# A change to a kernel

A Trainium2 kernel in Tile. Each change is traced through the code before it is run; then its result is given, and at the end why.

## The inputs

From the reference program:

~~~python
kernel_name = 'mk_decoder_preln_d4_seqx_r8_669df8'
~~~

The reference program's inputs, by name, type and shape:

~~~text
x: float32 [8, 128, 256]
ctx_1024: float32 [8, 128, 128]
fside_BxSx2_0: float32 [8, 128, 2]
mask_BxS2_bf1: bool [8, 128]
L0_attn_Wq: float32 [256, 256]
L0_attn_bq: float32 [256]
L0_attn_Wk: float32 [256, 256]
L0_attn_bk: float32 [256]
L0_attn_Wv: float32 [256, 256]
L0_attn_bv: float32 [256]
L0_attn_Wp: float32 [256, 256]
L0_attn_bp: float32 [256]
L0_xattn_Wq: float32 [256, 256]
L0_xattn_Wkv: float32 [128, 512]
L0_xattn_Wout: float32 [256, 256]
L0_xattn_bout: float32 [256]
L0_ffn_gate_w: float32 [1024, 256]
L0_ffn_gate_b: float32 [1024]
L0_ffn_val_w: float32 [1024, 256]
L0_ffn_val_b: float32 [1024]
L0_ffn_out_w: float32 [256, 1024]
L0_ffn_out_b: float32 [256]
L1_attn_W_q: float32 [256, 256]
L1_attn_W_kv: float32 [256, 256]
L1_attn_W_o: float32 [256, 256]
L1_xattn_Wq: float32 [256, 2048]
L1_xattn_Wk: float32 [128, 2048]
L1_xattn_Wv: float32 [128, 2048]
L1_xattn_Wo: float32 [2048, 256]
L1_xattn_gq: float32 [128]
L1_xattn_gk: float32 [128]
L1_ffn_w_gate: float32 [256, 8]
L1_ffn_w1: float32 [8, 256, 512]
L1_ffn_w3: float32 [8, 256, 512]
L1_ffn_w2: float32 [8, 512, 256]
L2_attn_w_qkv: float32 [256, 768]
L2_attn_w_out: float32 [256, 256]
L2_attn_decay_param: float32 [16]
L2_xattn_Wq: float32 [256, 256]
L2_xattn_bq: float32 [256]
L2_xattn_Wk: float32 [128, 256]
L2_xattn_bk: float32 [256]
L2_xattn_Wv: float32 [128, 256]
L2_xattn_bv: float32 [256]
L2_xattn_Wkv_dca: float32 [128, 512]
L2_xattn_bkv_dca: float32 [512]
L2_xattn_qn_w: float32 [16]
L2_xattn_qn_b: float32 [16]
L2_xattn_kn_w: float32 [16]
L2_xattn_kn_b: float32 [16]
L2_xattn_kn_dca_w: float32 [16]
L2_xattn_kn_dca_b: float32 [16]
L2_xattn_Wo: float32 [256, 256]
L2_xattn_bo: float32 [256]
L2_ffn_W_base: float32 [256, 256]
L2_ffn_b_base: float32 [256]
L2_ffn_A_s: float32 [256, 16]
L2_ffn_B_s: float32 [16, 256]
L2_ffn_A_r: float32 [6, 256, 16]
L2_ffn_B_r: float32 [6, 16, 256]
L2_ffn_W_router: float32 [256, 6]
L2_ffn_b_router: float32 [6]
L3_attn_W_in: float32 [256, 8512]
L3_attn_conv_w: float32 [4352, 4]
L3_attn_conv_b: float32 [4352]
L3_attn_A: float32 [64]
L3_attn_D: float32 [64]
L3_attn_dt_bias: float32 [64]
L3_attn_norm_w: float32 [4096]
L3_attn_W_out: float32 [4096, 256]
L3_xattn_Wq: float32 [256, 2048]
L3_xattn_Wk: float32 [128, 1024]
L3_xattn_Wv: float32 [128, 1024]
L3_xattn_Wo: float32 [2048, 256]
L3_ffn_down_w: float32 [256, 128]
L3_ffn_down_b: float32 [128]
L3_ffn_up_w: float32 [128, 256]
L3_ffn_up_b: float32 [256]
L3_ffn_router_w: float32 [256, 8]
L3_ffn_router_b: float32 [8]
L3_ffn_shared_w1: float32 [128, 128]
L3_ffn_shared_b1: float32 [128]
L3_ffn_shared_w2: float32 [128, 128]
L3_ffn_shared_b2: float32 [128]
L3_ffn_core_w: float32 [256, 256]
L3_ffn_core_b: float32 [256]
L3_ffn_e0_w1: float32 [128, 128]
L3_ffn_e0_b1: float32 [128]
L3_ffn_e0_w2: float32 [128, 128]
L3_ffn_e0_b2: float32 [128]
L3_ffn_e1_w1: float32 [128, 256]
L3_ffn_e1_b1: float32 [256]
L3_ffn_e1_w2: float32 [256, 128]
L3_ffn_e1_b2: float32 [128]
L3_ffn_e2_w1: float32 [128, 384]
L3_ffn_e2_b1: float32 [384]
L3_ffn_e2_w2: float32 [384, 128]
L3_ffn_e2_b2: float32 [128]
L3_ffn_e3_w1: float32 [128, 512]
L3_ffn_e3_b1: float32 [512]
L3_ffn_e3_w2: float32 [512, 128]
L3_ffn_e3_b2: float32 [128]
L3_ffn_e4_w1: float32 [128, 128]
L3_ffn_e4_b1: float32 [128]
L3_ffn_e4_w2: float32 [128, 128]
L3_ffn_e4_b2: float32 [128]
L3_ffn_e5_w1: float32 [128, 256]
L3_ffn_e5_b1: float32 [256]
L3_ffn_e5_w2: float32 [256, 128]
L3_ffn_e5_b2: float32 [128]
L3_ffn_e6_w1: float32 [128, 384]
L3_ffn_e6_b1: float32 [384]
L3_ffn_e6_w2: float32 [384, 128]
L3_ffn_e6_b2: float32 [128]
L3_ffn_e7_w1: float32 [128, 512]
L3_ffn_e7_b1: float32 [512]
L3_ffn_e7_w2: float32 [512, 128]
L3_ffn_e7_b2: float32 [128]
~~~

## The kernel

This version passes the check below. Parts that the changes do not touch are left out, as marked.

~~~python
from contextlib import ExitStack
from itertools import groupby
import concourse.bass as bass
import concourse.tile as tile
from concourse import mybir
from concourse._compat import with_exitstack
F32 = mybir.dt.float32
BF16 = mybir.dt.bfloat16
U8 = mybir.dt.uint8
U32 = mybir.dt.uint32
I32 = mybir.dt.int32
AF = mybir.ActivationFunctionType
ALU = mybir.AluOpType
AX = mybir.AxisListType
P = 128
B = 8
S = 128
D = 256
NC = D // P
T = B * S
# ... lines 21 to 27 left out
C_ID, C_LE, C_GT, C_CAUS, C_BO16, C_ONES = 0, 128, 256, 384, 512, 640
C_HM16, C_HM8, C_IOTA, C_COST, C_FREQ, C_NST = 768, 776, 792, 800, 808, 812
# ... lines 30 to 34 left out
def mm(nc, out, pairs):
    for i, (lhsT, rhs) in enumerate(pairs):
        nc.tensor.matmul(out, lhsT, rhs, start=(i == 0), stop=(i == len(pairs) - 1))
class Ctx:
# ... lines 39 to 51 left out
    def mmt(self, shape=(P, 512), dtype=F32):
        return self.psum(shape, dtype, "mm", 4)
    def trt(self, shape=(P, 4, P), dtype=F32):
        return self.psum(shape, dtype, "tr", 2)
    def ot(self, shape=(P, D)):
        return self.psum(shape, F32, "o", 2)
    def pot(self):
        return self.psum((P, 4, P), F32, "po", 1)
    def banks(self, scores=None):
# ... lines 61 to 63 left out
        self.ps = self.bank.enter_context(
            self.tc.tile_pool(name=f"ps{self.turn}", bufs=2, space=bass.MemoryType.PSUM, reuse_waits="tile")
# ... lines 66 to 68 left out
    def weights(self, pack, rows=None):
# ... lines 70 to 81 left out
    def exp_table(self, keep=True):
        ins = self.nc.scalar.preload_act_table_set("natural_log_exp_and_others")
        if keep:
            self.tc.keep_in_program_order(ins)
# ... lines 86 to 89 left out
        nc.scalar.activation(out, t, AF.Exp, scale=-0.5)
# ... lines 91 to 97 left out
    def norm(self, bias=None):
        nc, x = self.nc, self.x
        stats = self.sm.tile([P, B, 6], F32, name="ln_stats")
        mv = self.sm.tile([P, B, 2], F32, name="ln_mv")
        rstd = self.sm.tile([P, B], F32, name="ln_rstd")
        for b in range(B):
            nc.vector.bn_stats(stats[:, b, :], x[:, b, :])
            nc.vector.bn_aggr(mv[:, b, :], stats[:, b, :])
        var = self.sm.tile([P, B], F32, name="ln_var")
        nc.vector.tensor_scalar(var, mv[:, :, 1], 1e-05, None, ALU.add)
        self.exp_table()
        self.rsqrt(rstd, var)
        xn = self.xp.tile([P, B, D], F32, name="xn", bufs=1)
        xnT = self.xp.tile([P, NC, T], F32, name="xnT", bufs=1)
        for b in range(B):
            nc.vector.tensor_scalar(
                xn[:, b, :], x[:, b, :], mv[:, b, 0:1], rstd[:, b : b + 1], ALU.subtract, ALU.mult
            )
            if bias is not None:
                nc.gpsimd.tensor_tensor(x[:, b, :], x[:, b, :], bias, ALU.add)
        for g in range(2):
            for c in range(NC):
                pt = self.trt()
                for j in range(4):
                    nc.tensor.transpose(pt[:, j, :], xn[:, 4 * g + j, c * P : (c + 1) * P], self.ident)
                self.evac(xnT[:, c, g * 512 : (g + 1) * 512], pt.rearrange("p j t -> p (j t)"))
        return xn, xnT
    def add_x(self, b, y):
        self.nc.vector.tensor_tensor(self.x[:, b, :], y, self.x[:, b, :], ALU.add)
def tok(b):
    return slice(b * S, (b + 1) * S)
def scores(k, psc, q, kb):
    for r in range(4):
        rows = slice(32 * r, 32 * r + 32)
# ... lines 132 to 138 left out
        pt = k.trt()
# ... lines 140 to 142 left out
def l0_attn(k):
# ... lines 144 to 148 left out
    _, xnT = k.norm(bp)
    H, HD = 16, 16
    with k.tc.tile_pool(name="l0a", bufs=2) as wk_:
        qT = wk_.tile([P, NC, T], F32, name="qT", bufs=1)
# ... lines 153 to 160 left out
        for g in range(2):
            ts_ = slice(g * 512, (g + 1) * 512)
            for o in range(NC):
                pm = k.mmt()
                mm(nc, pm, [(wq[:, c, o * P : (o + 1) * P], xnT[:, c, ts_]) for c in range(NC)])
                nc.scalar.activation(qT[:, o, ts_], pm, AF.Identity, bias=bq[:, o : o + 1])
                pm = k.mmt()
# ... lines 168 to 174 left out
        for b in range(B):
            pv = k.ot()
            mm(nc, pv, [(xnT[:, c, tok(b)], wv[:, c, :]) for c in range(NC)])
            for o in range(NC):
                cs = slice(o * P, (o + 1) * P)
# ... lines 180 to 187 left out
        S_, PO, OS, PB, OB, PY = {}, {}, {}, {}, {}, {}
# ... lines 189 to 216 left out
        def divided(b):
            pb = PB[b].rearrange("p g (r e) -> p g r e", e=32)
            rec = k.sm.tile([P, 4, 4], F32, name="rec")
            nc.vector.reciprocal(rec, pb[:, :, :, HD])
            ob = OB[b] = wk_.tile([P, NC, 4, 2, HD], F32, name="ob")
            for o in range(NC):
                js = slice(2 * o, 2 * o + 2)
                nc.vector.tensor_tensor(
                    ob[:, o].rearrange("p r j d -> p j r d"),
                    pb[:, js, :, 0:HD],
                    rec[:, js, :].unsqueeze(3).to_broadcast([P, 2, 4, HD]),
                    ALU.mult,
                )
        def project(b):
            ov = OB[b].rearrange("p o r j d -> p (o r j d)").rearrange("p (t s) -> p s t", s=2)
            py = PY[b] = k.ot()
            mm(nc, py, [(ov[:, s_, :], wp[:, s_, :]) for s_ in range(2)])
# ... lines 234 to 252 left out
        pt = k.trt()
        for r in range(4):
            k.nc.tensor.transpose(pt[:, r, :], src(g)[:, r, :], k.ident)
        out.append(wk_.tile([P, 4, P], F32, name="pT", bufs=5))
# ... lines 257 to 267 left out
def in_step(k, n, *stages):
    with k.tc.manual_schedule():
        for t in range(n + max(lag for lag, _ in stages)):
            for lag, f in stages:
                if 0 <= t - lag < n:
                    f(t - lag)
def l0_xattn(k):
# ... lines 275 to 278 left out
    wo = w[:, 1024:1536].rearrange("p (c n) -> p c n", c=NC)
    _, xnT = k.norm(r[:, 0:256])
    H, HD = 32, 8
    with k.tc.tile_pool(name="l0x", bufs=2) as wk_, ExitStack() as inner:
# ... lines 283 to 301 left out
        qT = wk_.tile([P, NC, T], F32, name="qT", bufs=1)
# ... lines 303 to 328 left out
        for b0 in range(0, B, n):
# ... lines 330 to 339 left out
            ts_ = slice(b0 * S, (b0 + n) * S)
# ... lines 341 to 357 left out
        wk_ = inner.enter_context(k.tc.tile_pool(name="l0xa", bufs=2, reuse_waits="tile"))
        k.banks({"tr": 3, "po": 1})
        SC, PT = {}, {}
        S_, PO, OS, PB, OB, OT, PY = {}, {}, {}, {}, {}, {}, {}
# ... lines 362 to 390 left out
        def values(u):
# ... lines 392 to 395 left out
            for j, pT in enumerate(PT.pop(u)):
                for r in range(4):
                    nc.tensor.matmul(
# ... lines 399 to 403 left out
                        skip_group_check=True,
                    )
        def last(f):
            return lambda u: f(u // NC) if u % NC else None
# ... lines 408 to 411 left out
        def divided(b):
            pb = PB[b].rearrange("p j (r o e) -> p j r o e", r=4, o=NC)
            rec = k.sm.tile([P, 4, 4, NC], F32, name="rec32")
            nc.vector.reciprocal(rec, pb[:, :, :, :, HD])
            ob = OB[b] = wk_.tile([P, NC, 4, 4, HD], F32, name="ob")
            for o in range(NC):
                nc.vector.tensor_tensor(
                    ob[:, o].rearrange("p r j d -> p j r d"),
                    pb[:, :, :, o, 0:HD],
                    rec[:, :, :, o].unsqueeze(3).to_broadcast([P, 4, 4, HD]),
                    ALU.mult,
                )
# ... lines 424 to 430 left out
        def project(b):
            PY[b] = k.ot()
            mm(nc, PY[b], [(OT[b][:, c, :], wo[:, c, :]) for c in range(NC)])
# ... lines 434 to 439 left out
def l0_ffn(k):
# ... lines 441 to 444 left out
    with k.tc.tile_pool(name="l0f", bufs=2) as wk_:
# ... lines 446 to 462 left out
        wo = wb[:, 2, :].rearrange("p (c n) -> p c n", c=8)
        for _ in range(4):
# ... lines 465 to 502 left out
        for b in range(B):
            next(pieces)
            h = wk_.tile([P, FF], F32, name="h")
            for n in range(2):
                cs = slice(n * 512, (n + 1) * 512)
# ... lines 508 to 533 left out
            py = k.ot()
            mm(nc, py, [(hT[:, c, :], wo[:, c, :]) for c in range(8)])
            nc.vector.scalar_tensor_tensor(x[:, b, :], py, gh, x[:, b, :], ALU.mult, ALU.add)
def l1_attn(k):
# ... lines 538 to 541 left out
    H, HD = 16, 16
    with k.tc.tile_pool(name="l1a", bufs=2) as wk_:
# ... lines 544 to 546 left out
        for dst, l, rr in ((wqf, wqn, fwd), (wkf, wkn, fwd), (wof, invT, woT)):
            for o in range(NC):
                pm = k.ot()
                mm(nc, pm, [(l[:, c, o * P : (o + 1) * P], rr[:, c, :]) for c in range(NC)])
                k.evac(dst[:, o, :], pm)
        _, xnT = k.norm()
        G = 4
        for b0 in range(0, B, G):
            qk = []
            for wt, nm in ((wqf, "qf"), (wkf, "kf")):
                f = wk_.tile([P, G, D], F32, name=nm)
                for i in range(G):
                    pm = k.ot()
# ... lines 560 to 570 left out
            q, kv = qk
            cum = wk_.tile([P, G, D], F32, name="cum")
            for i in range(0, G, 2):
                pm = k.mmt()
# ... lines 575 to 590 left out
            for i in range(G):
                zT = wk_.tile([P, NC, P], F32, name="zT")
                turned(k, z[:, i, :], lambda g0, m: zT, NC)
                py = k.ot()
                mm(nc, py, [(zT[:, c, :], wof[:, c, :]) for c in range(NC)])
                k.add_x(b0 + i, py)
def folds(k, pool):
    nc = k.nc
    def tile_(shape, name):
        return pool.tile([P, *shape], F32, name=name, bufs=2)
# ... lines 601 to 613 left out
    for name, to, wv_at, wo_at, kv in (("p4", k.wvo1, 1536, 2048, KV_ALL), ("p10", k.wvo3, 1280, 1536, KV_HALF)):
        n = max(kv) + 1
        for hg in range(4):
# ... lines 617 to 621 left out
            for g in range(2):
                pm = k.mmt((P, 2, D))
# ... lines 624 to 629 left out
    for hg in range(4):
# ... lines 631 to 633 left out
        for c in range(NC):
            pm = k.mmt((P, 4, P))
# ... lines 636 to 641 left out
class Heads:
# ... lines 643 to 645 left out
    def bank(self, tag, shape=(P, 4, P), bufs=1):
        return self.k.ps.tile(list(shape), F32, tag=tag, name="ps_" + tag, bufs=bufs)
    def sbuf(self, name, bufs=1):
# ... lines 649 to 651 left out
        pt = self.bank("tr", bufs=2)
# ... lines 653 to 663 left out
    def output(self, u):
        k = self.k
        b, hg = divmod(u, 4)
        if hg == 0:
            self.po[b] = self.bank("o", (P, D), 2)
        uT = self.uT.pop(u)
        for j in range(4):
            k.nc.tensor.matmul(
                self.po[b], uT[:, j, :], self.wvo[:, 4 * hg + j, :], start=hg + j == 0, stop=hg + j == 6
            )
        if hg == 3:
            k.add_x(b, self.po.pop(b))
def l1_xattn(k):
# ... lines 677 to 682 left out
    with (
        k.tc.tile_pool(name="l1x", bufs=2, reuse_waits="tile") as wk_,
        k.tc.tile_pool(name="l1xw", bufs=1, reuse_waits="tile") as wp,
    ):
# ... lines 687 to 695 left out
        _, xnT = k.norm()
        k.banks()
        h = Heads(k, wk_, wvo)
        Q, K, R, QN, KN, QT, KT, SC = ({} for _ in range(8))
        def queries(u):
            b, hg = divmod(u, 4)
            Q[u] = h.bank("q")
            mm(nc, Q[u], [(xnT[:, c, tok(b)], wq[:, hg, c, :]) for c in range(NC)])
        def keys(u):
            b, hg = divmod(u, 4)
            K[u] = h.bank("k")
            mm(nc, K[u], [(k.ctxT[:, b, :], wkk[:, hg, :])])
# ... lines 708 to 738 left out
        def soften(u):
# ... lines 740 to 745 left out
            sums = k.sm.tile([P, 4], F32, name="sums")
# ... lines 747 to 771 left out
def softmax_small(k, lg, probs):
# ... lines 773 to 776 left out
    nc.vector.tensor_tensor(lg, lg, mx.unsqueeze(2).to_broadcast([P, B, n]), ALU.subtract)
    nc.scalar.activation(lg, lg, AF.Exp)
    nc.vector.tensor_reduce(mx, lg, AX.X, ALU.add)
    nc.vector.reciprocal(mx, mx)
    nc.vector.tensor_tensor(probs, lg, mx.unsqueeze(2).to_broadcast([P, B, n]), ALU.mult)
EXPERTS, CHOICES = 8, 2
BLOCKS = (CHOICES * T + EXPERTS * (P - 1)) // P
# ... lines 784 to 792 left out
def places(k, pool, hots):
    nc = k.nc
    E = EXPERTS
    def small(name, shape, dtype=F32):
        return pool.tile([P, *shape], dtype, name=name, bufs=1)
    m = small("m_to", (B, E))
    nc.vector.tensor_tensor(m, hots[0], hots[1], ALU.add)
    before = small("m_before", (B + 1, E))
# ... lines 801 to 803 left out
    pr = k.ot((P, B * E + E))
    mm(
        nc, pr[:, 0 : B * E],
        [
            (k.c[:, C_LE : C_LE + P], m.rearrange("p b e -> p (b e)")),
# ... lines 809 to 813 left out
    full = small("m_full", (8,))
    nc.vector.tensor_scalar(full, iota, float(P), None, ALU.mult)
    more = small("m_more", (E, 8))
# ... lines 817 to 822 left out
    n = small("m_n", (E,))
    nc.vector.tensor_reduce(n, more, AX.X, ALU.add)
    ends = small("m_ends", (E,))
    ones = k.ones[:, 0:E]
    nc.vector.tensor_tensor_scan(ends, ones, n, 0.0, ALU.mult, ALU.add)
    first = small("m_first", (E,))
    nc.vector.tensor_tensor(first, ends, n, ALU.subtract)
    nc.vector.tensor_scalar(first, first, float(P), -1.0, ALU.mult, ALU.add)
    at = small("m_at", (B, E))
# ... lines 832 to 837 left out
    place = small("m_place", (CHOICES, B))
    for c in range(CHOICES):
        t = small(f"m_t{c}", (B, E))
        nc.vector.tensor_tensor(t, at, hots[c], ALU.mult)
        nc.vector.tensor_reduce(place[:, c, :], t, AX.X, ALU.add)
    idx = small("m_idx", (CHOICES, B), U32)
    nc.vector.tensor_copy(idx, place)
    count = small("m_count", (BLOCKS,))
# ... lines 846 to 848 left out
    past = small("m_past", (BLOCKS, E))
# ... lines 850 to 857 left out
    whose = small("m_whose", (BLOCKS,), I32)
    nc.vector.tensor_copy(whose, count)
    return idx, whose
def l1_ffn(k):
    nc, a = k.nc, k.a
    E, I = EXPERTS, 512
    w1, w3 = k.moe_w or moe_weights(k)
    with k.tc.tile_pool(name="l1f", bufs=2, reuse_waits="tile") as wk_:
# ... lines 866 to 870 left out
        xn, xnT = k.norm()
        pl = k.ot((P, B, 8))
        for b in range(B):
            mm(nc, pl[:, b, :], [(xnT[:, c, tok(b)], wg[:, c, :]) for c in range(NC)])
# ... lines 875 to 882 left out
        for c in range(CHOICES):
            for b in range(B):
# ... lines 885 to 890 left out
                for other in sent:
                    k.tc.declare_no_dep(ins.ins, other.ins, reason="rows go to different places")
                sent.append(ins)
        k.banks()
        XT, H, HT = {}, {}, {}
        def bank(tag, shape, bufs=1):
            return k.ps.tile(list(shape), F32, tag=tag, name="ps_" + tag, bufs=bufs)
        def fetch(i):
# ... lines 899 to 901 left out
            for c in range(NC):
                nc.tensor.transpose(pt[:, c, :], xs[:, c * P : (c + 1) * P], k.ident)
# ... lines 904 to 906 left out
        def up(i):
            at = WH[i] = nc.tensor.value_load(whose[0:1, i : i + 1], min_val=0, max_val=(E - 1) * 1024)
            xT = XT.pop(i)
# ... lines 910 to 917 left out
        def turn(i):
            pt = bank("t", (P, 4, P))
            h = H.pop(i)
            for c in range(4):
                nc.tensor.transpose(pt[:, c, :], h[:, c, :], k.ident)
            HT[i] = wk_.tile([P, 4, P], F32, name="hT")
            nc.scalar.copy(HT[i], pt)
        def down(i):
            at = WH.pop(i)
            hT = HT.pop(i)
            py = bank("y", (P, D))
            mm(nc, py, [(hT[:, c, :], w2[:, bass.ds(at + c * D, D)]) for c in range(4)])
            y = wk_.tile([P, D], F32, name="y")
            nc.vector.tensor_copy(y, py)
            nc.sync.dma_start(k.rows_out[i * P : (i + 1) * P, :], y)
        in_step(k, BLOCKS, (2, turn), (1, up), (0, fetch), (2, down))
        for b in range(B):
            for c in range(CHOICES):
                yg = wk_.tile([P, D], F32, name="yg", bufs=8)
                nc.gpsimd.indirect_dma_start(
                    out=yg,
                    out_offset=None,
                    in_=k.rows_out,
                    in_offset=bass.IndirectOffsetOnAxis(ap=idx[:, c, b : b + 1], axis=0),
                )
                nc.vector.scalar_tensor_tensor(
                    k.x[:, b, :], yg, top[:, b, c : c + 1], k.x[:, b, :], ALU.mult, ALU.add
                )
def l2_attn(k):
    nc, a = k.nc, k.a
    w = k.weights(a["p6"])
# ... lines 949 to 1000 stand in the diff
    wq = w[:, 0:512].rearrange("p (c n) -> p c n", c=NC)
    wm, wd = w[:, 512:1024], w[:, 1024:1536]
    wo = w[:, 1536:2048].rearrange("p (c n) -> p c n", c=NC)
    bkv = w[:, 2048:2560]
    knw, knb = w[:, 2560:2576], w[:, 2576:2592]
    bq, bo, qnw, qnb = r[:, 0:256], r[:, 256:512], r[:, 512:528], r[:, 528:544]
    _, xnT = k.norm(bo)
    H, HD, G = 16, 16, 4
    with k.tc.tile_pool(name="l2x", bufs=2) as wk_, ExitStack() as inner:
        pr = inner.enter_context(k.tc.tile_pool(name="l2xp", bufs=2))
        cm = pr.tile([P, B, S], F32, name="cm", bufs=1)
        cd = pr.tile([P, B, S], F32, name="cd", bufs=1)
        nc.gpsimd.memset(cm, 0.0)
        nc.gpsimd.memset(cd, 0.0)
        nc.gpsimd.tensor_copy(cm[:, :, 0:SM], k.ctxT[:, :, 0:SM])
        nc.gpsimd.tensor_copy(cd[:, :, SM:S], k.ctxT[:, :, SM:S])
        def ln(t, wt, bt):
            n = t.shape[1]
            m = k.sm.tile([P, n], F32, name="hm")
            v = k.sm.tile([P, n], F32, name="hv")
            sq = pr.tile([P, n, HD], F32, name="hsq")
            nc.vector.tensor_reduce(m, t, AX.X, ALU.add)
            nc.vector.tensor_scalar(m, m, 1.0 / HD, None, ALU.mult)
            nc.vector.tensor_tensor(t, t, m.unsqueeze(2).to_broadcast([P, n, HD]), ALU.subtract)
            nc.scalar.activation(sq, t, AF.Square)
            nc.vector.tensor_reduce(v, sq, AX.X, ALU.add)
            nc.scalar.activation(v, v, AF.Sqrt, scale=1.0 / HD, bias=k.eps6)
            nc.vector.reciprocal(v, v)
# ... lines 1029 to 1031 left out
        qT = wk_.tile([P, NC, T], F32, name="qT", bufs=1)
        kb = wk_.tile([P, NC, 2, T], F32, name="kb", bufs=1)
        va = wk_.tile([P, B, H, 2, 32], F32, name="va", bufs=1)
        nc.gpsimd.memset(va, 0.0)
        sides = (k.c[:, C_LE + SM - 1 : C_LE + SM], k.c[:, C_GT + SM - 1 : C_GT + SM])
        for t, side in enumerate(sides):
# ... lines 1038 to 1040 left out
        for b0 in range(0, B, G):
            qs = pr.tile([P, G, D], F32, name="qs")
            ks = pr.tile([P, G, D], F32, name="ks")
            for i in range(G):
                b = b0 + i
                pq = k.ot()
                mm(nc, pq, [(xnT[:, c, tok(b)], wq[:, c, :]) for c in range(NC)])
                nc.vector.tensor_tensor(qs[:, i, :], pq, bq, ALU.add)
                pk = k.mmt((P, H, 2, HD))
# ... lines 1050 to 1056 left out
                for t, side in enumerate(sides):
# ... lines 1058 to 1060 left out
            ts_ = slice(b0 * S, (b0 + G) * S)
            for src, isk in ((qs, False), (ks, True)):
                for c in range(NC):
                    pt = k.trt()
                    for i in range(G):
                        nc.tensor.transpose(pt[:, i, :], src[:, i, c * P : (c + 1) * P], k.ident)
                    pf = pt.rearrange("p j t -> p (j t)")
                    if not isk:
                        k.evac(qT[:, c, ts_], pf)
                        continue
                    nc.scalar.activation(kb[:, c, 0, ts_], pf, AF.Copy, scale=k.m16[:, 0:1])
                    nc.vector.tensor_scalar(kb[:, c, 1, ts_], pf, k.m16[:, 1:2], None, ALU.mult)
        inner.close()
        wk_ = inner.enter_context(k.tc.tile_pool(name="l2xa", bufs=2, reuse_waits="tile"))
        parts = ((0, SM), (SM, S))
        k.banks({"tr": 2, "po": 2})
        SC, PT = {}, {}
        S_, PO, OS, OB, OT, PY = {}, {}, {}, {}, {}, {}
        act, dve = nc.scalar.copy, nc.vector.tensor_copy
        def score(b):
            psc = SC[b] = k.sct()
            for o in range(NC):
                scores(k, lambda r, n: psc[:, r, o * 256 : o * 256 + n], qT[:, o, tok(b)], kb[:, o, :, tok(b)])
            s = S_[b] = wk_.tile([P, 4, 4, P], F32, name="s", bufs=3)
            act(s.rearrange("p r g t -> p (r g t)"), psc.rearrange("p r n -> p (r n)"))
        def less_max(b):
            sv = S_[b].rearrange("p r g t -> p (r g) t")
            mx = k.sm.tile([P, 2, H], F32, name="mx2")
            sc = SC.pop(b).rearrange("p r (g t) -> p (r g) t", t=P)
            for n, (u, e) in enumerate(parts):
                nc.vector.tensor_reduce(mx[:, n, :], sc[:, :, u:e], AX.X, ALU.max)
                nc.gpsimd.tensor_tensor(
                    sv[:, :, u:e], sv[:, :, u:e], mx[:, n, :].unsqueeze(2).to_broadcast([P, H, e - u]), ALU.subtract
                )
        def exp(b):
            sf = S_[b].rearrange("p r g t -> p (r g t)")
            nc.scalar.activation(sf, sf, AF.Exp, scale=HD**-0.5)
        def turn_p(b):
            PT[b] = all_turned(k, wk_, lambda g: S_[b][:, :, g, :], [dve, dve, act, act])
        def values(b):
            PO[b] = [k.pot(), k.pot()]
            for g, pT in enumerate(PT.pop(b)):
# ... lines 1103 to 1113 left out
        def divided(b):
            ob = OB[b] = wk_.tile([P, NC, 2, 2, 2, HD], F32, name="ob")
            for u in range(2):
                pb = back_turned(k, OS[b][u]).rearrange("p g (c t e) -> p (g c) t e", c=2, t=2)
                rec = k.sm.tile([P, 8, 2], F32, name="rec")
                nc.vector.reciprocal(rec, pb[:, :, :, HD])
                w2 = wk_.tile([P, 8, 2, HD], F32, name="w2")
                nc.vector.tensor_tensor(
                    w2, pb[:, :, :, 0:HD], rec.unsqueeze(3).to_broadcast([P, 8, 2, HD]), ALU.mult
                )
                wv = w2.rearrange("p (o j c) t d -> p o j c t d", o=NC, j=2)
                for o in range(NC):
                    nc.gpsimd.tensor_tensor(
                        ob[:, o, u].rearrange("p c j d -> p j c d"), wv[:, o, :, :, 0, :], wv[:, o, :, :, 1, :], ALU.add
                    )
        def turn_out(b):
            OT[b] = wk_.tile([P, NC, P], F32, name="oT")
            pt = k.ot((P, NC, P))
            obf = OB[b].rearrange("p o u c j d -> p o (u c j d)")
            for o in range(NC):
                nc.tensor.transpose(pt[:, o, :], obf[:, o, :], k.ident)
            dve(OT[b], pt)
        def project(b):
            PY[b] = k.ot()
            mm(nc, PY[b], [(OT[b][:, c, :], wo[:, c, :]) for c in range(NC)])
        in_step(
            k, B,
            (4, turn_out), (0, score), (2, turn_p), (0, less_max), (2, values), (4, project),
            (4, lambda b: k.add_x(b, PY[b])), (3, divided), (1, exp), (2, copied),
        )
def l2_ffn(k):
    nc, a = k.nc, k.a
    E, R = 6, 16
# ... lines 1147 to 1154 left out
    _, xnT = k.norm(bb)
    pl = k.ot((P, B, E))
    for b in range(B):
        mm(nc, pl[:, b, :], [(xnT[:, c, tok(b)], wr[:, c, :]) for c in range(NC)])
# ... lines 1159 to 1163 left out
    _, hots = top2(k, probs)
# ... lines 1165 to 1168 left out
    with k.tc.tile_pool(name="l2f", bufs=2) as wk_:
        for b in range(B):
            pu = k.ot((P, 1 + E, R))
            mm(nc, pu, [(xnT[:, c, tok(b)], wa[:, c, :]) for c in range(NC)])
# ... lines 1173 to 1179 left out
            pt = k.trt((N, P))
            nc.tensor.transpose(pt, hw, k.ident)
            hT = wk_.tile([N, P], F32, name="hT")
            k.evac(hT, pt)
            py = k.ot()
            mm(nc, py, [(xnT[:, c, tok(b)], wb[:, c, :]) for c in range(NC)] + [(hT, wB)])
            k.add_x(b, py)
def l3_attn(k):
    nc, a = k.nc, k.a
    H, HD, DI = 64, 64, 4096
    parts = k.tc.dram_tile([3, H, B, S], BF16, name="parts")
    K = 3 + 3 * 2 * B
    with (
        k.tc.tile_pool(name="l3a", bufs=1, reuse_waits="tile") as wk_,
        k.tc.tile_pool(name="l3aw", bufs=1, reuse_waits="tile") as wp,
    ):
        def tile_(shape, name, bufs=1, pool=wk_):
            return pool.tile([P, *shape], F32, name=name, bufs=bufs)
        XZ, WO = {}, {}
        def load(p):
            XZ[p] = tile_([2, NC, 2 * P], "wxz", 3, wp)
            WO[p] = tile_([2, D], "wo", 4, wp)
# ... lines 1202 to 1220 left out
        _, xnT = k.norm()
# ... lines 1222 to 1225 left out
        own = wk_.tile([K, H // 2, S], BF16, name="own")
# ... lines 1227 to 1233 left out
        dt_ = tile_([B, H], "dt")
        k.banks({})
        def bank(tag, bufs=2):
            return k.ps.tile([P, 512], F32, tag=tag, name="ps_" + tag, bufs=bufs)
        XC, ZS, EE, DTX, YG, PO = {}, {}, {}, {}, {}, {}
        PAD = {}
        def project(n, wt, at, g):
            xp = PAD[n] if n in PAD else pads[n % 2]
            pm = bank("xz")
            mm(nc, pm, [(wt[:, c, at], xnT[:, c, g * 512 : (g + 1) * 512]) for c in range(NC)])
            nc.scalar.copy(xp[:, 4 * g : 4 * g + 4, 3:], pm.rearrange("p (b s) -> p b s", s=S))
# ... lines 1245 to 1259 left out
        def sums(n):
            nc.sync.dma_start(
                upto[n % 2][0:3].rearrange("p k s -> p (k s)"),
                parts[:, 2 * n : 2 * n + 2].rearrange("q h b s -> q (h b s)"),
            )
        def decay(n, i):
# ... lines 1266 to 1268 left out
            pm = bank("xz")
# ... lines 1270 to 1278 left out
        def weigh(n):
            nc.vector.tensor_tensor(EE[n], EE[n], gT.unsqueeze(1).to_broadcast([P, 2, B, S]), ALU.mult)
# ... lines 1281 to 1293 left out
        PY = {}
        def scan(n):
            dtx, ee = DTX.pop(n), EE.pop(n)
            for g in range(2):
                py = PY[n, g] = bank("ty")
                for i in range(4):
                    for h in range(2):
                        mm(
                            nc, py[h * HD : (h + 1) * HD, i * S : (i + 1) * S],
                            [(dtx[:, 4 * g + i, h, :], ee[:, h, 4 * g + i, :])],
                        )
        def skip(n):
            YG[n] = tile_([T], "yg", 4)
            xc = XC.pop(n).rearrange("p b s -> p (b s)")
            for g in range(2):
                ts_ = slice(g * 512, (g + 1) * 512)
# ... lines 1310 to 1312 left out
        def gate(n, g):
# ... lines 1314 to 1316 left out
            ts_ = slice(g * 512, (g + 1) * 512)
# ... lines 1318 to 1322 left out
        def weighted(n):
            wo = WO[n // 2][:, n % 2, :]
# ... lines 1325 to 1335 left out
        def output(some, b):
            for n in some:
                nc.tensor.matmul(
                    PO[b // 2][:, b % 2 * D : (b % 2 + 1) * D], YG[n][:, tok(b)], WO[n // 2][:, n % 2, :],
                    start=False, stop=n == 31 and b % 2 == 1,
                )
        with k.tc.manual_schedule():
# ... lines 1343 to 1369 left out
            cs = ze.rearrange("p i b h -> p (i b h)")[:, 0:512]
# ... lines 1371 to 1484 left out
            for b in range(B):
                output((30, 31), b)
            pr = bank("ty")
            for b in range(B):
                mm(nc, pr[:, b : b + 1], [(ssq[:, tok(b)], k.ones[:, 0:1])])
            ms, rms = (k.sm.tile([P, B], F32, name=n) for n in ("ms", "rms"))
            nc.vector.tensor_scalar(ms, pr[:, 0:B], 1.0 / DI, 1e-05, ALU.mult, ALU.add)
            k.exp_table(False)
# ... lines 1493 to 1498 left out
def l3_xattn(k):
    nc = k.nc
    HD = 128
    wk_ = k.l3x
# ... lines 1503 to 1507 left out
    _, xnT = k.norm()
    k.banks()
    h = Heads(k, wk_, wvo)
    TT, SC, SUM = {}, {}, {}
    def queries(u):
        b, hg = divmod(u, 4)
        pq = h.bank("q", bufs=2)
        for j in range(4):
            mm(nc, pq[:, j, :], [(wqk[:, c, 4 * hg + j, :], xnT[:, c, tok(b)]) for c in range(NC)])
        TT[u] = h.sbuf("tT", 2)
        nc.scalar.copy(TT[u], pq)
    def score(u):
        b = u // 4
        psc = h.bank("sc")
        t = TT.pop(u)
# ... lines 1523 to 1528 left out
        nc.gpsimd.tensor_tensor(s, s, mx.unsqueeze(2).to_broadcast([P, 4, P]), ALU.subtract)
    def soften(u):
        s = h.p[u]
        nc.scalar.activation(s, s, AF.Exp, scale=HD**-0.5)
        sums = k.sm.tile([P, 4], F32, name="sums")
        nc.vector.tensor_reduce(sums, s, AX.X, ALU.add)
        nc.vector.reciprocal(sums, sums)
        nc.vector.tensor_scalar(sums, sums, anyk[:, u // 4 : u // 4 + 1], None, ALU.mult)
        nc.gpsimd.tensor_tensor(s, s, sums.unsqueeze(2).to_broadcast([P, 4, P]), ALU.mult)
    in_step(
        k, 4 * B,
        (2, soften), (0, queries), (3, h.turn_p), (1, score), (3, h.mix), (4, h.output),
    )
def l3_ffn(k):
# ... lines 1543 to 1547 left out
    core = w[:, 768:1280].rearrange("p (c n) -> p c n", c=NC)
# ... lines 1549 to 1557 left out
    _, xnT = k.norm()
# ... lines 1559 to 1561 left out
    pl = k.ot((P, B, 8))
    for b in range(B):
        mm(nc, pl[:, b, :], [(xnT[:, c, tok(b)], rw[:, c, :]) for c in range(NC)])
    lb = k.sm.tile([P, 8], F32, name="lb")
    nc.vector.tensor_tensor(lb, rb, k.c[:, C_COST : C_COST + 8], ALU.subtract)
# ... lines 1567 to 1573 left out
    nc.vector.tensor_tensor(gs, top[:, :, 1], top[:, :, 0], ALU.subtract)
    nc.scalar.activation(g[:, 1, :], gs, AF.Exp)
    nc.vector.tensor_scalar(gs, g[:, 1, :], 1.0, None, ALU.add)
    nc.vector.reciprocal(g[:, 0, :], gs)
# ... lines 1578 to 1584 left out
    nc.vector.tensor_tensor(rest, gs.unsqueeze(2).to_broadcast([P, B, 8]), wt, ALU.subtract)
    gall = k.sm.tile([P, B, 8], F32, name="gall")
    nc.vector.tensor_copy(gall, gs.unsqueeze(2).to_broadcast([P, B, 8]))
    with k.tc.tile_pool(name="l3f", bufs=2) as wk_:
# ... lines 1589 to 1593 left out
        for e, h in enumerate(HID):
# ... lines 1595 to 1597 left out
        pc = k.ot((8, P))
# ... lines 1599 to 1601 left out
        gh = wk_.tile([P, T], F32, name="gh", bufs=1)
        gx = wk_.tile([P, NC, T], F32, name="gx", bufs=1)
        for h in range(2):
            ts_ = slice(h * 512, (h + 1) * 512)
            ph = k.mmt()
            mm(nc, ph, [(dw[:, c, :], xnT[:, c, ts_]) for c in range(NC)])
            nc.scalar.activation(gh[:, ts_], ph, AF.Gelu, bias=db)
        for c in range(NC):
            nc.scalar.activation(gx[:, c, :], xnT[:, c, :], AF.Gelu)
        acc = wk_.tile([P, B, P], F32, name="acc", bufs=1)
        sh = wk_.tile([P, T], F32, name="sh", bufs=1)
        for h in range(2):
            ts_ = slice(h * 512, (h + 1) * 512)
            ph = k.mmt()
            mm(nc, ph, [(sw1, gh[:, ts_])])
            nc.scalar.activation(sh[:, ts_], ph, AF.Gelu, bias=sb1)
        for b in range(B):
            pt = k.trt((8, 2, P))
            nc.tensor.transpose(pt[:, 0, :], rest[:, b, :], k.ident)
            nc.tensor.transpose(pt[:, 1, :], gall[:, b, :], k.ident)
            wT = wk_.tile([8, 2, P], F32, name="wT")
            k.evac(wT, pt)
            ps = k.ot((P, P))
            mm(nc, ps, [(sh[:, tok(b)], sw2)])
            nc.vector.tensor_tensor(acc[:, b, :], ps, sb2, ALU.add)
            pz = k.ot((P, P))
# ... lines 1628 to 1630 left out
        for e, hid in enumerate(HID):
            n = hid // P
            for h in range(2):
                ts_ = slice(h * 512, (h + 1) * 512)
                u = wk_.tile([P, 4, 512], F32, name="u")
                for c in range(n):
                    pu = k.mmt()
                    mm(nc, pu, [(w1[:, c0 + c, :], gh[:, ts_])])
                    nc.scalar.activation(u[:, c, :], pu, AF.Gelu, bias=b1[:, c0 + c : c0 + c + 1])
                for i in range(4):
                    b = 4 * h + i
                    py = k.ot((P, P))
                    mm(nc, py, [(u[:, c, tok(i)], w2[:, c0 + c, :]) for c in range(n)])
                    nc.vector.scalar_tensor_tensor(
                        acc[:, b, :], py, wt[:, b, e : e + 1], acc[:, b, :], ALU.mult, ALU.add
                    )
            c0 += n
        for b in range(B):
            pt = k.trt((P, P))
            nc.tensor.transpose(pt, acc[:, b, :], k.ident)
            oT = wk_.tile([P, P], F32, name="oT")
            k.evac(oT, pt)
            py = k.ot()
            mm(nc, py, [(gx[:, c, tok(b)], core[:, c, :]) for c in range(NC)] + [(oT, up)])
            k.add_x(b, py)
LAYERS = [
    l0_attn, l0_xattn, l0_ffn,
    l1_attn, l1_xattn, l1_ffn,
    l2_attn, l2_xattn, l2_ffn,
    l3_attn, l3_xattn, l3_ffn,
]
@with_exitstack
def decoder(ctx: ExitStack, tc: tile.TileContext, a, out):
    nc = tc.nc
    k = Ctx(nc, tc, a)
    const = ctx.enter_context(tc.tile_pool(name="const", bufs=1))
    k.xp = ctx.enter_context(tc.tile_pool(name="xp", bufs=1))
    k.sm = ctx.enter_context(tc.tile_pool(name="sm", bufs=2))
    k.c = const.tile([P, C_N], F32, name="consts")
    nc.sync.dma_start(k.c, a["consts"])
    k.x = const.tile([P, B, D], F32, name="x")
    for g in range(2):
        nc.scalar.dma_start(k.x[:, 4 * g : 4 * g + 4, :], a["x"][4 * g : 4 * g + 4].rearrange("b s d -> s b d"))
    k.ident = k.c[:, C_ID : C_ID + P]
# ... lines 1675 to 1684 stand in the diff
        n = m.shape[1]
        nc.vector.tensor_reduce(m, k.c[:, at : at + 4 * n].rearrange("p (r j) -> p j r", j=n), AX.X, ALU.add)
    k.bank = ctx.enter_context(ExitStack())
    k.banks()
    k.ctxT = const.tile([P, B, S], F32, name="ctxT")
    k.cx = const.tile([P, B, P], F32, name="cx")
    nc.scalar.dma_start(k.cx, a["ctx_1024"].rearrange("b s d -> s b d"))
    turned(k, k.cx.rearrange("p b d -> p (b d)"), lambda g, m: k.ctxT[:, g : g + m, :], B)
    k.rows_in = tc.dram_tile([BLOCKS * P, D], F32, name="rows_in")
    k.rows_out = tc.dram_tile([BLOCKS * P, D], F32, name="rows_out")
    zero = const.tile([P, D], F32, name="zero_rows")
    nc.gpsimd.memset(zero, 0.0)
    k.zero_b = const.tile([P, P], BF16, name="zero_b")
    nc.gpsimd.memset(k.zero_b, 0.0)
    k.less_own = tc.dram_tile([2 * B, 2 * B, S], BF16, name="less_own")
    with tc.tile_pool(name="start", bufs=1) as start:
        rows = start.tile([2 * B, 2 * B, S], BF16, name="less_own_rows")
        nc.gpsimd.tensor_scalar(
            rows, k.c[0 : 2 * B, C_ID : C_ID + 2 * B].unsqueeze(2).to_broadcast([2 * B, 2 * B, S]), -1.0, None, ALU.mult
        )
        nc.gpsimd.dma_start(k.less_own, rows)
    nc.gpsimd.dma_start(
        k.rows_in.rearrange("(n p) d -> p n d", p=P), zero.unsqueeze(1).to_broadcast([P, BLOCKS, D])
    )
    k.mb = const.tile([P, B, S], F32, name="mb")
    k.anyk = const.tile([P, B], F32, name="anyk")
    k.wvo1, k.wvo3 = (tc.dram_tile([P, 16, D], F32, name=n) for n in ("wvo1", "wvo3"))
    k.wqk3 = tc.dram_tile([P, NC, 16, P], F32, name="wqk3")
    with tc.tile_pool(name="mask", bufs=1) as start:
        mu = start.tile([P, B, S], U8, name="mu")
# ... lines 1715 to 1719 left out
        nc.vector.tensor_scalar(k.mb, k.mb, 1.0, -NEG, ALU.subtract, ALU.mult)
    if l0_ffn not in LAYERS:
        with tc.tile_pool(name="folds", bufs=2) as pool:
            for _ in folds(k, pool):
# ... lines 1724 to 1726 left out
    for home, some in groupby(LAYERS, lambda f: homes.get(f, "wp0")):
        with ExitStack() as pools:
            if home == "wp2":
                k.l3x = pools.enter_context(tc.tile_pool(name="l3x", bufs=2, reuse_waits="tile"))
            if home:
                bufs = 1 if home == "moe" else 2
                pool = pools.enter_context(tc.tile_pool(name=home, bufs=bufs, reuse_waits="tile"))
# ... lines 1734 to 1742 left out
def _arrays(i):
    import numpy as np
    f32 = np.float32
    def rows(m):
# ... lines 1747 to 1752 left out
    def cols(v):
        return v.reshape(-1, P).T
    a = {n: i[n] for n in ("x", "ctx_1024", "fside_BxSx2_0")}
    a["mask_BxS2_bf1"] = np.ascontiguousarray(i["mask_BxS2_bf1"]).view(np.uint8)
    at = np.arange(P)
    c = np.zeros((P, C_N), f32)
    c[:, C_ID : C_ID + P] = np.eye(P)
    c[:, C_LE : C_LE + P] = at[:, None] <= at[None, :]
    c[:, C_GT : C_GT + P] = at[:, None] > at[None, :]
    c[:, C_CAUS : C_CAUS + P] = np.where(at[None, :] <= at[:, None], 0.0, NEG)
    c[:, C_BO16 : C_BO16 + P] = at[:, None] // 16 == at[None, :] // 16
    c[:, C_ONES : C_ONES + P] = 1.0
    c[:, C_HM16 : C_HM16 + 8] = at[:, None] // 16 == np.arange(8)
# ... lines 1766 to 1769 left out
    c[:, C_NST : C_NST + S] = at != 0
# ... lines 1771 to 1773 left out
    a["p0"] = pack(*(rows(p(n).T) for n in ("Wq", "Wk", "Wv", "Wp")), cols(p("bq")), cols(p("bk")))
# ... lines 1775 to 1777 left out
    a["p1"] = pack(rows(p("Wq")), rows(p("Wkv")), rows(p("Wout")))
# ... lines 1779 to 1781 left out
    a["p2"] = np.stack([rows(p(n).T) for n in ("gate_w", "val_w", "out_w")])
# ... lines 1783 to 1793 left out
    a["p3"] = pack(
        rows(p("W_q")), rows(p("W_kv")), rows(p("W_o").T),
        rows(np.kron(eye, fwd).astype(f32)), rows(np.kron(eye, inv).astype(f32)),
# ... lines 1797 to 1800 left out
    a["p4"] = np.stack(
        [
            pack(
                rows(p("Wq")[:, h : h + 512]), p("Wk")[:, h : h + 512], p("Wv")[:, h : h + 512],
                rows(p("Wo")[h : h + 512]),
# ... lines 1806 to 1811 left out
    a["p5g"] = np.ascontiguousarray(rows(p("w_gate")))
    a["p5"] = np.stack([pack(rows(p("w1")[e]), rows(p("w3")[e]), rows(p("w2")[e])) for e in range(8)])
    def p(n):
        return i["L2_attn_" + n]
    a["p6"] = pack(rows(p("w_qkv")), rows(p("w_out")), cols(np.repeat(p("decay_param"), 16)))
# ... lines 1817 to 1821 left out
    def two(main, last):
        return np.concatenate(
            [np.broadcast_to(main, (SM, main.size)), np.broadcast_to(last, (DCA, last.size))]
        )
    a["p7"] = pack(
        rows(p("Wq")), p("Wk"), p("Wv"), wd, rows(p("Wo")), two(bm, bd),
# ... lines 1828 to 1833 left out
    a["p8"] = pack(
        rows(p("W_base")), rows(np.concatenate([p("A_s"), ar], 1)),
        below(np.concatenate([p("B_s"), p("B_r").reshape(96, D)])), rows(p("W_router")),
# ... lines 1837 to 1841 left out
    a["p9"] = pack(
        rows(wi[:, 8192:]), p("conv_w").reshape(34, P, 4).transpose(1, 0, 2).reshape(P, -1),
# ... lines 1844 to 1846 left out
    a["p9s"] = np.stack(
        [
            pack(
                rows(wi[:, 4096 + h : 4096 + h + 512]), rows(wi[:, h : h + 512]), rows(p("W_out")[h : h + 512])
# ... lines 1851 to 1856 left out
    a["p10"] = np.stack(
        [
            pack(
                rows(p("Wq")[:, 512 * h : 512 * h + 512]), p("Wk")[:, 256 * h : 256 * h + 256],
                p("Wv")[:, 256 * h : 256 * h + 256], rows(p("Wo")[512 * h : 512 * h + 512]),
# ... lines 1862 to 1868 left out
    a["p11"] = pack(
        rows(p("down_w")), p("up_w"), p("shared_w1"), p("shared_w2"), rows(p("core_w")),
        rows(p("router_w")),
# ... lines 1872 to 1892 left out
~~~

## The check

Each version is built for the chip and then run in the instruction-level simulator with its race detector on. The run must end, and the outputs must be finite and agree with the reference within bounds. A version can fail by a data race, a semaphore race, a deadlock, NaN or inf, wrong values, a read of memory that it has not written, or a refusal by the build. The simulator fills memory that was never written with NaN and refuses most reads of bytes that still belong to an earlier tile. Tile gives a tile its slot at its first write; tiles of one tag take their slots in the order in which the code first writes them, while other ready work may be reordered; a deadlock over slots is found when the kernel is built. The race detector takes semaphore waits and drains, with what follows from them, as order. Queue order serves between TensorE's matmuls and transposes, except in the row-tile case below; on another engine it does not order a compute instruction's write after an earlier compute instruction's read, whatever the distance. It also counts as data races, when nothing orders them, two engines on one PSUM bank and 32-partition quadrant, reads included; two matmuls from different row tiles of one tiling mode into one bank and quadrant; and two Pool instructions in which different Q7 cores both read or both write the same 16 partitions, the cores being counted from each operand's start partition. A wait on an engine's compute instruction covers its earlier compute instructions. Most reads of SBUF or PSUM bytes last written under another tensor's name are refused, padding included.

## Change 1, to the kernel above

~~~diff
--- before.py
+++ after.py
@@ -949,52 +949,102 @@
     wqkv = w[:, 0:1536].rearrange("p (c n) -> p c n", c=NC)
     wo = w[:, 1536:2048].rearrange("p (c n) -> p c n", c=NC)
     dp = w[:, 2048:2050]
-    _, xnT = k.norm()
-    with k.tc.tile_pool(name="l2a", bufs=2) as wk_:
+    HALF = 4 * S
+    with k.tc.tile_pool(name="l2a", bufs=2, reuse_waits="tile") as wk_:
         dec = k.sm.tile([P, 2], F32, name="dec")
+        k.exp_table()
         nc.scalar.activation(dec, dp, AF.Exp, scale=-1.0)
         nc.vector.tensor_scalar(dec, dec, 1.0, None, ALU.add)
         nc.vector.reciprocal(dec, dec)
-        dt_ = wk_.tile([P, NC, B, S], F32, name="dect", bufs=1)
-        nst = k.c[:, C_NST : C_NST + S].unsqueeze(1).to_broadcast([P, B, S])
+        dt_ = wk_.tile([P, NC, 4, S], F32, name="dect", bufs=1)
+        nst = k.c[:, C_NST : C_NST + S].unsqueeze(1).to_broadcast([P, 4, S])
         for o in range(NC):
             nc.vector.tensor_scalar(dt_[:, o, :, :], nst, dec[:, o : o + 1], None, ALU.mult)
-        qT = wk_.tile([P, NC, T], F32, name="qT", bufs=1)
-        kT = wk_.tile([P, NC, T], F32, name="kT", bufs=1)
-        kvT = wk_.tile([P, NC, T], F32, name="kvT", bufs=1)
+        heads = wk_.tile([P, NC, 4, 32], F32, name="heads", bufs=1)
+        feats = wk_.tile([P, NC, P], F32, name="feats", bufs=1)
+        nc.gpsimd.memset(heads, 0.0)
         for o in range(NC):
-            for g in range(2):
-                ts_ = slice(g * 512, (g + 1) * 512)
-                for n, dst in ((0, qT), (1, kT), (2, kvT)):
-                    pm = k.mmt()
-                    cs = slice(n * D + o * P, n * D + (o + 1) * P)
-                    mm(nc, pm, [(wqkv[:, c, cs], xnT[:, c, ts_]) for c in range(NC)])
-                    if n < 2:
-                        t = wk_.tile([P, 512], F32, name="t")
-                        nc.vector.tensor_scalar(t, pm, 0.0, None, ALU.min)
-                        nc.scalar.activation(t, t, AF.Exp)
-                        nc.vector.scalar_tensor_tensor(dst[:, o, ts_], pm, 0.0, t, ALU.max, ALU.add)
-                    else:
-                        nc.vector.tensor_tensor(dst[:, o, ts_], pm, kT[:, o, ts_], ALU.mult)
-            rkv = wk_.tile([P, T], F32, name="rkv")
-            rks = wk_.tile([P, T], F32, name="rks")
-            dd = dt_[:, o, :, :].rearrange("p b s -> p (b s)")
-            nc.vector.tensor_tensor_scan(rkv, dd, kvT[:, o, :], 0.0, ALU.mult, ALU.add)
-            nc.vector.tensor_tensor_scan(rks, dd, kT[:, o, :], 0.0, ALU.mult, ALU.add)
-            nc.gpsimd.tensor_tensor(rks, rks, qT[:, o, :], ALU.mult)
-            nc.gpsimd.tensor_tensor(rkv, rkv, qT[:, o, :], ALU.mult)
-            for g in range(2):
-                ts_ = slice(g * 512, (g + 1) * 512)
-                pd = k.mmt()
-                mm(nc, pd, [(k.c[:, C_BO16 : C_BO16 + P], rks[:, ts_])])
-                den = wk_.tile([P, 512], F32, name="den")
-                nc.vector.tensor_scalar(den, pd, 1e-06, None, ALU.max)
-                nc.vector.reciprocal(den, den)
-                nc.vector.tensor_tensor(qT[:, o, ts_], rkv[:, ts_], den, ALU.mult)
-        for b in range(B):
-            py = k.ot()
-            mm(nc, py, [(qT[:, c, tok(b)], wo[:, c, :]) for c in range(NC)])
-            k.add_x(b, py)
+            nc.gpsimd.tensor_copy(
+                heads[:, o, :, 8 * o : 8 * o + 8],
+                k.c[:, C_HM16 : C_HM16 + 8].unsqueeze(1).to_broadcast([P, 4, 8]),
+            )
+        pt = k.trt((P, NC, P))
+        for o in range(NC):
+            nc.tensor.transpose(pt[:, o, :], heads[:, o].rearrange("p j h -> p (j h)"), k.ident)
+        nc.vector.tensor_copy(feats, pt)
+        _, xnT = k.norm()
+        K, V, Q, Z, RKV, DEN, REC, PB, PY = ({} for _ in range(9))
+        def tile_(name, bufs=2):
+            return wk_.tile([P, HALF], F32, name=name, bufs=bufs)
+        def project(s, n, to):
+            g, o = divmod(s, NC)
+            to[s] = k.mmt()
+            cs = slice(n * D + o * P, n * D + (o + 1) * P)
+            mm(nc, to[s], [(wqkv[:, c, cs], xnT[:, c, g * HALF : (g + 1) * HALF]) for c in range(NC)])
+        def elu(s, of, name):
+            z = of[s]
+            e, z1 = tile_("e"), tile_("z1")
+            nc.scalar.activation(e, z, AF.Exp)
+            nc.scalar.activation(z1, z, AF.Identity, bias=k.one)
+            of[s] = tile_(name)
+            return lambda: nc.vector.scalar_tensor_tensor(of[s], e, 1.0, z1, ALU.min, ALU.max)
+        def keys(s):
+            Z[s] = elu(s, K, "k")
+        def queries(s):
+            Z[s] = elu(s, Q, "q")
+        def scan(s):
+            dd = dt_[:, s % NC].rearrange("p b s -> p (b s)")
+            kv, rkv, rks = tile_("kv", 1), tile_("rkv", 4), tile_("rks")
+            Z.pop(s)()
+            nc.vector.tensor_tensor(kv, V.pop(s), K[s], ALU.mult)
+            nc.vector.tensor_tensor_scan(rks, dd, K.pop(s), 0.0, ALU.mult, ALU.add)
+            nc.vector.tensor_tensor_scan(rkv, dd, kv, 0.0, ALU.mult, ALU.add)
+            RKV[s] = rkv, rks
+        def weigh(s):
+            rkv, rks = RKV[s]
+            Z.pop(s)()
+            nc.vector.tensor_tensor(rks, rks, Q[s], ALU.mult)
+            nc.vector.tensor_tensor(rkv, rkv, Q.pop(s), ALU.mult)
+        def sums(s):
+            g, o = divmod(s, NC)
+            rks = RKV[s][1]
+            if o == 0:
+                DEN[g] = k.trt((P, P))
+            for j in range(4):
+                nc.tensor.matmul(
+                    DEN[g][32 * j : 32 * j + 32, :], heads[:, o, j, :], rks[:, tok(j)],
+                    start=o == 0, stop=o == 1, skip_group_check=True,
+                )
+        def inverse(g):
+            r = REC[g] = wk_.tile([P, P], F32, name="rec")
+            nc.vector.tensor_scalar(r, DEN.pop(g), 1e-06, None, ALU.max)
+            nc.vector.reciprocal(r, r)
+        def spread(g):
+            r = REC.pop(g)
+            for o in range(NC):
+                PB[g, o] = k.mmt()
+                for j in range(4):
+                    rows = slice(32 * j, 32 * j + 32)
+                    nc.tensor.matmul(PB[g, o][:, tok(j)], feats[rows, o, :], r[rows], start=True, stop=True)
+        def divided(g):
+            for o in range(NC):
+                rkv = RKV[2 * g + o][0]
+                nc.vector.tensor_tensor(rkv, rkv, PB.pop((g, o)), ALU.mult)
+        def output(g):
+            for j in range(4):
+                b = 4 * g + j
+                PY[b] = k.ot()
+                mm(nc, PY[b], [(RKV[2 * g + o][0][:, tok(j)], wo[:, o, :]) for o in range(NC)])
+                k.add_x(b, PY.pop(b))
+        def last(f):
+            return lambda s: f(s // NC) if s % NC else None
+        in_step(
+            k, NC * 2,
+            (0, lambda s: project(s, 1, K)), (0, keys), (0, lambda s: project(s, 2, V)),
+            (1, sums), (1, last(inverse)), (0, scan),
+            (0, lambda s: project(s, 0, Q)), (1, last(spread)), (0, queries), (1, last(divided)),
+            (0, weigh), (1, last(output)),
+        )
 def l2_xattn(k):
     nc, a = k.nc, k.a
     w, r = k.weights(a["p7"], a["r7"])
@@ -1675,10 +1725,10 @@
     k.ones = k.c[:, C_ONES : C_ONES + P]
     k.ident_b = const.tile([P, P], BF16, name="ident_b")
     nc.vector.tensor_copy(k.ident_b, k.ident)
-    small = const.tile([P, 3], F32, name="small")
-    for i, value in enumerate((1e-05, 1e-06, 1.5707963267948966)):
+    small = const.tile([P, 4], F32, name="small")
+    for i, value in enumerate((1e-05, 1e-06, 1.5707963267948966, 1.0)):
         nc.gpsimd.memset(small[:, i : i + 1], value)
-    k.eps5, k.eps6, k.half_pi = (small[:, i : i + 1] for i in range(3))
+    k.eps5, k.eps6, k.half_pi, k.one = (small[:, i : i + 1] for i in range(4))
     masks = const.tile([P, 6], F32, name="masks")
     k.m16, k.m8 = masks[:, 0:2], masks[:, 2:6]
     for m, at in ((k.m16, C_HM16), (k.m8, C_HM8)):
~~~

### Trace

1. The diff, hunk by hunk.
- Hunk 1, head of `l2_attn`: `k.norm()` moves down, pool `l2a` gets `reuse_waits="tile"`, `k.exp_table()` is added, `dect` shrinks to [P, 2, 4, 128].
- New SBUF tiles `heads` [P, 2, 4, 32] and `feats` [P, 2, 128], built by a GpSimd memset, two copies and two transposes into one `tr` tile.
- The body becomes twelve stages under `in_step`, n = 4, with s = 2g + o. PSUM tags `mm` (4 slots), `tr` (2), `o` (2). SBUF tags `e`, `z1`, `k`, `q`, `kv`, `rkv`, `rks`, `rec`.
- Hunk 2: `small` grows to four columns; `k.one` is column 3.

2. Is `k.one` written before its read? The loop runs `memset(small[:, i : i + 1], value)` for i = 0..3 in the same tile, so column 3 holds 1.0 under the name `small`. It is an fp32 [P, 1] bias on ScalarE, legal. Closed.

3. `heads` and `feats`. `memset(heads, 0.0)` covers all bytes; the copy puts `C_HM16[p, h]` = (p // 16 == h) into columns 8o..8o+7 for every j. All GpSimd operands start at partition 0 and lie in SBUF. The transpose of `heads[:, o]` as [128, 128] gives `feats[32j + h', o, p]` = 1 when h' = 8o + p // 16. Two transposes fill columns 0..127 and 128..255 of one bank, and nothing accumulates. `tensor_copy(feats, pt)` reads only written columns. This check ends clean.

4. Is the new elu the old one? Old: max(z, 0) + exp(min(z, 0)). New: max(min(exp z, 1), z + 1). For z > 0 this is max(1, z + 1) = z + 1. For z <= 0 it is max(exp z, z + 1) = exp z, since exp z >= z + 1. An inf in `e` needs z above about 88, on projections of normalised rows; the input scales are not printed, so this stays a remote possibility. `elu` keeps `z = of[s]` before rebinding `of[s]`, and the closure reads `of[s]` later, when it names the SBUF tile. `Z[s]` is set by `keys`, popped by `scan`, set by `queries`, popped by `weigh`. The order holds.

5. Scan. `dd` is 512 wide with a zero at position 0 of each of four sequences (`C_NST` is `at != 0`), so the state restarts per batch, as before. `kv = V * K` has one PSUM input. Values agree with the old code.

6. Slots of `mm`, trip by trip. t = 0: K0, V0, Q0, each read in the same trip (ScalarE in `keys` and `queries`, VectorE in `scan`). t = 1: K1, V1, Q1 likewise. t = 2: K2, V2, Q2, then `spread(0)` takes PB00 and PB01. At PB00 the previous three tiles are K2, V2, Q2; K1..Q1 are long read, so a slot is free. PB01 needs K2's slot, read by `keys(2)` earlier in the trip. t = 3: K3 needs V2's slot, read in `scan(2)`; V3 needs Q2's, read in `queries(2)`; Q3 needs PB00's, read in `divided(0)` at t = 2. t = 4: PB10 and PB11 follow tiles already read. Every release precedes the next first write in program order, so no cycle forms here.

7. SBUF slots. `rkv` has 4 slots for s = 0..3, no reuse. `rks` has 2: rks2 is written in `scan(2)` at t = 2, and rks0's last read is `sums(0)` at t = 1; rks3 at t = 3 follows `sums(1)` at t = 2. `e` and `z1` alternate: the keys pair is read in `scan`, the queries pair in `weigh`, each before the tag's next-but-one write. `kv` with one slot is read in the same `scan`. `tr`: pt, the norm's tiles, DEN0 (t = 1 to 2), DEN1 (t = 3 to 4); at most two live. The pool holds about 4 + 1 + 1 + 4·4 + 2 + 8 + 4 + 1 = 37 KiB, against dect 8, three 8 KiB tiles and 24 KiB more before. It shrinks. No deadlock or space fault shows.

8. `sums`: can four groups share the DEN bank? Output j is partitions 32j..32j+31, 128 columns; lhsT is [128, 32], a column tile with all 128 rows. The Trainium skill, "PSUM — Partial Sum Buffer", states that a first matmul clears the written-bits only in the quadrants it writes, and that groups in different quadrants of a bank are independent. At o = 0 each j starts its quadrant; at o = 1 each j adds. Row 32j + h' then holds the sum of head h' for batch j; rows h' = 16..31 hold zeros, written. Between the two trips no other matmul targets that bank. Column tiles may share a bank. The question closes.

9. `inverse`. `max(DEN, 1e-06)` then reciprocal gives finite values everywhere, 1e6 in the unused rows. `feats` is zero in those rows, so they add nothing. Finite.

10. `spread`: may these four matmuls share a bank? The line is `nc.tensor.matmul(PB[g, o][:, tok(j)], feats[rows, o, :], r[rows], start=True, stop=True)` with `rows = slice(32 * j, 32 * j + 32)`. Both operands start at partition 32j and span 32 rows. The Trainium skill, "TensorE: Matmul & The Clock Gate", states that the row tile position follows the operands' start partition, and that such small-K matmuls run concurrently. So j = 0, 1, 2, 3 are row tiles 0, 32, 64, 96 of one tiling mode, K = 32, M = 128. `PB[g, o] = k.mmt()` is allocated once outside the j loop: [128, 512] fp32, 2 KiB per partition, exactly one bank. j = 0 writes columns 0..127, j = 1 columns 128..255, j = 3 columns 384..511, each on all four quadrants. The four are consecutive on TensorE. They share the inputs `feats` and `r`, so the only wait they need stands before the first; their outputs are disjoint, so no data dependency lies between them. The PSUM page warns that different row tiles writing one bank and quadrant collide, and leaves their synchronisation to software. The check says queue order does not serve across row tiles. No printed line puts a wait or drain between j = 0 and j = 1. The arithmetic would be right (1/den of head 8o + p // 16 for batch j), but the accesses race, first at g = 0, o = 0, in trip t = 2.

11. Legality of the same line. Start partitions 0, 32, 64, 96 are allowed tile positions, and the printed `scores` already slices `rows` in 32s, giving each r its own `psc[:, r, ...]`. Its matmul lines are left out. Nothing printed makes the build refuse.

12. Remaining places. `divided` multiplies rkv·q by PB, one PSUM input. `output(g)` uses `RKV[2g + o][0]` with `wo[:, o, :]`, as the old qT did; PY alternates two slots, each read by `add_x` at once. The removed block held no explicit waits. These hold.

13. Weighing. Slots, first writes and values close in steps 2 to 9 and 12. The overflow of step 4 is only possible. The row-tile conflict of step 10 is present on every schedule, at the first `spread`. The forecast is a data race on the PSUM bank of `PB[0, 0]`.

Verdict before the run: it fails with a data race (chance of passing: 9 in 100).

### Result

The version failed with a data race.

~~~text
PsumBankConflict: PSUM bank conflict (core 0): PE WRITE(ps_mm_7218) and the earlier PE WRITE(ps_mm_7218) both use PSUM bank 5, partitions 0-31, and nothing orders them: the earlier instruction is PE instruction #2973 and engine PE is only synchronized with PE instructions through #2970. PSUM collision: two Tensor Engine matmuls from different row tiles (stationary operands at SBUF partitions 0 and 32, tiling mode 32x128) write the same PSUM bank quadrant (partitions 0-127 and 0-127) without ordering. The PE array runs different row tiles of one tiling mode concurrently; on trn2 this is NRT error 1004 (PSUM_COLLISION) at 4 or more fp32 columns per matmul and silently wrong sums at 1-2 columns.
Prior Instruction I-7219 :  PE Matmult wait:S[DVE_49]>=1166 out=[dt.float32@ps_mm_7218_set:[[512, 128], [1, 128]]] in=[dt.float32@rec_7205_set:[[128, 32], [1, 128]], dt.float32@feats_7055_set:[[256, 32], [1, 128]]] start_tensor_calc=True stop_tensor_calc=True tile_size=(32, 128) tile_position=(0, 0) 
Current Instruction I-7220 :  PE Matmult out=[dt.float32@ps_mm_7218_set+128:[[512, 128], [1, 128]]] in=[dt.float32@rec_7205_set+4096:[[128, 32], [1, 128]], dt.float32@feats_7055_set+8192:[[256, 32], [1, 128]]] start_tensor_calc=True stop_tensor_calc=True tile_size=(32, 128) tile_position=(32, 0) 
~~~

## Trying a fix

Step 10 found it: instructions I-7219 and I-7220 are `spread`'s j = 0 and j = 1, tile_position (0, 0) and (32, 0), both writing `ps_mm_7218` in bank 5. The repair keeps one bank but contracts all 128 rows, with `feats` zeroed outside block j.

~~~diff
--- before.py
+++ after.py
@@ -962,5 +962,6 @@
             nc.vector.tensor_scalar(dt_[:, o, :, :], nst, dec[:, o : o + 1], None, ALU.mult)
         heads = wk_.tile([P, NC, 4, 32], F32, name="heads", bufs=1)
-        feats = wk_.tile([P, NC, P], F32, name="feats", bufs=1)
+        feats = wk_.tile([P, NC, 4, P], F32, name="feats", bufs=1)
+        nc.gpsimd.memset(feats, 0.0)
         nc.gpsimd.memset(heads, 0.0)
         for o in range(NC):
@@ -972,5 +973,7 @@
         for o in range(NC):
             nc.tensor.transpose(pt[:, o, :], heads[:, o].rearrange("p j h -> p (j h)"), k.ident)
-        nc.vector.tensor_copy(feats, pt)
+        for j in range(4):
+            rows = slice(32 * j, 32 * j + 32)
+            nc.vector.tensor_copy(feats[rows, :, j, :], pt[rows, :, :])
         _, xnT = k.norm()
         K, V, Q, Z, RKV, DEN, REC, PB, PY = ({} for _ in range(9))
@@ -1025,6 +1028,5 @@
                 PB[g, o] = k.mmt()
                 for j in range(4):
-                    rows = slice(32 * j, 32 * j + 32)
-                    nc.tensor.matmul(PB[g, o][:, tok(j)], feats[rows, o, :], r[rows], start=True, stop=True)
+                    nc.tensor.matmul(PB[g, o][:, tok(j)], feats[:, o, j, :], r, start=True, stop=True)
         def divided(g):
             for o in range(NC):
~~~

Each `spread` matmul now spans all 128 rows, so no two row tiles meet in the bank and queue order serves. Other blocks contribute finite reciprocals times zero, so the values stay. `feats` grows from 1 to 4 KiB per partition, small beside the space the change frees. The four copies start in matching quadrants. A numerical or scheduling fault later than the first `spread` could still show, but none appears in the printed lines. Chance of passing: 88 in 100.

The patched version passed the check.

The pass confirms the cause and cures the fault: every `spread` matmul now contracts from partition 0 and stays in one row tile, where queue order serves (not run on a chip). The values also stay within bounds. No wait is added between the four matmuls; at the setup, the copies into `feats` now also wait for its memset. Given up are the overlap of the four row tiles and 3 KiB per partition for `feats`. The column tiles in `sums` write different quadrants and need no mending.

## Why change 1 failed

The check's row-tile clause decides the case. The Trainium skill, "PSUM — Partial Sum Buffer", gives the same rule: writes from different row tiles of one tiling mode into one bank and quadrant collide, disjoint columns or not. A chip would be harmed: at 128 columns per matmul, error 1004. Before the change, `C_BO16` was contracted over all 128 rows in one matmul per `pd`, so no second row tile wrote that bank.

The trace in hindsight. The forecast was right, by the real cause. Step 10 decided it: row tiles from the operands' start partitions, one bank per `k.mmt()` tile, and no wait between j = 0 and j = 1.

The run bears step 11 out: the build accepts the 32-row operands. Step 10 placed the race at g = 0, o = 0. The message shows o = 0: the `feats` addresses, 0 and +8192 (32 rows of 256 elements), carry no offset of 128. It names no g, but g = 0 fits, since `spread(0)` comes first in the queue with the same matmuls. The patched version's simulator run raised nothing on step 8's shared `DEN` bank, and its outputs were finite. Step 4's overflow would leave the arithmetic right, since `ALU.min` with 1.0 turns an inf in `e` into 1.

To carry over. When a change slices both matmul operands to fewer than 128 partitions at different starts, check which PSUM bank and quadrants each matmul writes: disjoint columns of one bank and quadrant still collide across row tiles of one tiling mode unless a wait or an explicit drain stands between them. A PSUM tile of its own for each row tile avoids this. A zero-masked operand over all 128 rows also does, by keeping such matmuls in one row tile, provided that the other operand is finite in every row.
